# A change to a kernel

A Trainium2 kernel in raw Bass. Each change is traced through the code before it is run; then its result is given, and at the end why.

## The inputs

From the reference program:

~~~python
kernel_name = 'mk_prb_d1_jaxref_r8_6bd542'
~~~

The reference program's inputs, by name, type and shape:

~~~text
L0_attn_x: float32 [8, 512, 128]
L0_attn_delta: float32 [128, 2, 1]
L0_attn_alpha: float32 [128, 2, 1]
L0_attn_beta: float32 [128, 2, 1]
L0_attn_gamma: float32 [128, 2]
L0_attn_omega: float32 [128]
L0_ffn_Wg: float32 [4, 128, 4]
L0_ffn_bg: float32 [4, 4]
L0_ffn_W1: float32 [4, 128, 512]
L0_ffn_b1: float32 [4, 512]
L0_ffn_W2: float32 [4, 512, 128]
L0_ffn_b2: float32 [4, 128]
~~~

## The kernel

This version passes the check below.

~~~python
from contextlib import ExitStack
import concourse.bass as bass
from concourse import mybir
F32 = mybir.dt.float32
F32R = mybir.dt.float32r
I32 = mybir.dt.int32
ALU = mybir.AluOpType
ACT = mybir.ActivationFunctionType
AX_X = mybir.AxisListType.X
def ema_and_routed_ffn_kernel(nc, x, delta, alpha, beta, gamma, omega, Wg, bg, W1, b1, W2, b2, out):
    B, T, H = x.shape
    R, _, E = Wg.shape
    F = W1.shape[2]
    N = delta.shape[1]
    P = 128
    FC = F // P
    STEPS = E * FC
    TILES = T // P
    NTILES = B * TILES
    PAIRS = B // 2
    SLOTS = B * R
    LAG = 3
    ZR = 4
    YR = 2
    TR = 4
    CH = B * T // (SLOTS // 2)
    HALVES = T // CH
    LN_EPS = 1e-05
    RSQRT_MAGIC = 0x5F3759DF
    NEWTON = 3
    EARLY = 2
    PER_SLOT = 2
    INTAKE_SLOTS = (B - EARLY) * TILES // PER_SLOT
    EMA_SCALE = (1.0 / N) ** 0.5
    ROWS = E * FC + E + 1
    assert INTAKE_SLOTS % 2 == 0 and EARLY == 2
    assert H == P and T == 512 and SLOTS % 2 == 0 and HALVES == 2 and STEPS == 16
    HI_ON_DVE = (3, 12)
    GATE_T_AT = 13
    TANH_AT = 12
    EARLY_T_AT = 1
    HI_ON_ACT = [j for j in range(STEPS) if j not in HI_ON_DVE]
    x_v = x.rearrange("b (t p) h -> b p t h", p=P)
    out_v = out.rearrange("b (t p) h -> b p t h", p=P)
    with ExitStack() as ctx:
        def sb(name, shape, dt=F32):
            return ctx.enter_context(nc.sbuf_tensor(name, shape, dt))
        def sem(name):
            return ctx.enter_context(nc.semaphore(name))
        x_tok = sb("x_tok", [P, NTILES, H])
        xn_early = sb("xn_early", [P, EARLY, TILES, H])
        xn_pair = sb("xn_pair", [P, PER_SLOT, H])
        xn_T = sb("xn_T", [P, B * T])
        state = sb("state", [P, B * T])
        attn_T = sb("attn_T", [P, B * T])
        w1_raw = sb("w1_raw", [P, E, F])
        w2_raw = sb("w2_raw", [P, E, FC, H])
        w1_hi = sb("w1_hi", [P, E, F], F32R)
        w1_lo = sb("w1_lo", [P, E, F], F32R)
        w2_hi = sb("w2_hi", [P, E, FC, H], F32R)
        w2_lo = sb("w2_lo", [P, E, FC, H], F32R)
        wg_raw = sb("wg_raw", [P, R, E])
        wg_split = sb("wg_split", [P, R, 2, E], F32R)
        bg_bc = sb("bg_bc", [P, R, E])
        rows = sb("rows", [ROWS, P])
        cols = sb("cols", [P, ROWS])
        cur_hi = sb("cur_hi", [P, 2, T], F32R)
        cur_lo = sb("cur_lo", [P, 2, T], F32R)
        h_hi = sb("h_hi", [P, ZR, T], F32R)
        h_lo = sb("h_lo", [P, ZR, T], F32R)
        lg = sb("lg", [P, TILES, E])
        top1 = sb("top1", [P, TILES])
        beats = sb("beats", [P, TILES, E, E])
        ties = sb("ties", [P, TILES, E, E])
        rank = sb("rank", [P, TILES, E])
        half_sel = sb("half_sel", [P, TILES, E])
        below = sb("below", [P, TILES, E])
        below_sel = sb("below_sel", [P, TILES, E])
        gap = sb("gap", [P, TILES])
        gate_arg = sb("gate_arg", [P, TILES, E])
        gate_tanh = sb("gate_tanh", [P, TILES, E])
        gate_w = sb("gate_w", [P, E, TILES])
        gate_T = sb("gate_T", [E * TILES, P])
        gate_rows = nc.dram_tensor("gate_rows", [E, T], F32, kind="Internal").ap()
        gate_bc = sb("gate_bc", [P, 2, E, T])
        weighted = sb("weighted", [P, TR, T])
        ident = sb("ident", [P, P])
        lower = sb("lower", [P, E, E])
        bn = sb("bn", [P, NTILES, 6])
        mv = sb("mv", [P, NTILES, 2])
        var_eps = sb("var_eps", [P, NTILES])
        half_bits = sb("half_bits", [P, NTILES], I32)
        newton = sb("newton", [P, NTILES])
        rstd = sb("rstd", [P, NTILES])
        ema_in = sb("ema_in", [P, 4, N])
        ema_e = sb("ema_e", [P, 2, N])
        ema_s = sb("ema_s", [P, 2, N])
        ema_pa = sb("ema_pa", [P, N])
        ema_q = sb("ema_q", [P, N])
        ema_c = sb("ema_c", [P, 3, N])
        omega_half = sb("omega_half", [P, 1])
        q_tab = sb("q_tab", [P, N, T])
        zeros = sb("zeros", [P, T])
        ema = sb("ema", [P, N, 1 + CH])
        pre = sb("pre", [P, CH])
        pre_tanh = sb("pre_tanh", [P, CH])
        warm = sb("warm", [P, 1])
        z = ctx.enter_context(nc.psum_tensor("z", [P, ZR, T], F32))
        y = ctx.enter_context(nc.psum_tensor("y", [P, YR, T], F32))
        misc = ctx.enter_context(nc.psum_tensor("misc", [P, 2, T], F32))
        b1_col = cols[:, 0:E * FC]
        b2_col = cols[:, E * FC:E * FC + E]
        omega_col = cols[:, E * FC + E:ROWS]
        x_in = [sem(f"x_in{b}") for b in range(EARLY + 1)]
        w1_in = [sem(f"w1_in{e}") for e in range(E)]
        w2_in = [sem(f"w2_in{e}") for e in range(E)]
        rows_in = sem("rows_in")
        gate_in = sem("gate_in")
        ema_coef_in = sem("ema_coef_in")
        ema_out_in = sem("ema_out_in")
        out_done = sem("out_done")
        consts = sem("consts")
        stats = sem("stats")
        rstd_step = sem("rstd_step")
        xn_ready = sem("xn_ready")
        intake_xn = sem("intake_xn")
        intake_psum = sem("intake_psum")
        intake_T = sem("intake_T")
        intake_state = sem("intake_state")
        xnT_psum = sem("xnT_psum")
        xnT_ready = sem("xnT_ready")
        state_ready = sem("state_ready")
        cols_psum = sem("cols_psum")
        cols_ready = sem("cols_ready")
        w_hi = sem("w_hi")
        w_lo = sem("w_lo")
        wg_ready = sem("wg_ready")
        ema_exp = sem("ema_exp")
        ema_chain = sem("ema_chain")
        q_ready = sem("q_ready")
        z_full = sem("z_full")
        gelu_done = sem("gelu_done")
        hi_act = sem("hi_act")
        hi_dve = sem("hi_dve")
        lo_done = sem("lo_done")
        y_full = sem("y_full")
        combined = sem("combined")
        added = sem("added")
        cur_hi_ready = sem("cur_hi_ready")
        cur_ready = sem("cur_ready")
        lg_psum = sem("lg_psum")
        gate_step = sem("gate_step")
        gap_done = sem("gap_done")
        tanh_done = sem("tanh_done")
        gate_ready = sem("gate_ready")
        gateT_psum = sem("gateT_psum")
        gateT_ready = sem("gateT_ready")
        rows_out = sem("rows_out")
        bc_in = [sem(f"bc_in{e}") for e in range(E)]
        ema_step = sem("ema_step")
        pre_tanh_done = sem("pre_tanh_done")
        final_T = sem("final_T")
        final_psum = sem("final_psum")
        final_ready = sem("final_ready")
        GATE_STEPS = 12
        EMA_STEPS = 7
        def wait(eng, s, value):
            if not isinstance(value, int) or value > 0:
                eng.wait_ge(s, value)
        def block_of(k, parity):
            turn = (k - parity) // 2
            return 2 * (turn // R) + parity, turn % R
        def tokens(b, size=T):
            return bass.ds(b * size, size)
        def intake_tokens(k):
            return bass.ds((EARLY * TILES + PER_SLOT * (k - 1)) * P, PER_SLOT * P)
        def run_slots(eng, slot):
            slot(0, 0, first=True)
            with eng.Fori(0, INTAKE_SLOTS // 2) as i:
                slot(2 * i + 1, 1, intake=True)
                slot(2 * i + 2, 0, intake=True)
            with eng.Fori(INTAKE_SLOTS // 2, SLOTS // 2 - 1) as i:
                slot(2 * i + 1, 1)
                slot(2 * i + 2, 0)
            slot(SLOTS - 1, 1, last=True)
        block = ctx.enter_context(nc.Block())
        @block.sync
        def _(sp):
            def load_x(b):
                sp.dma_start(x_tok[:, b * TILES:(b + 1) * TILES, :], x_v[b]).then_inc(x_in[b], 16)
            def load_w2(e):
                sp.dma_start(w2_raw[:, e], W2[e].rearrange("(c p) h -> p c h", p=P)).then_inc(w2_in[e], 16)
            load_x(0)
            load_w2(0)
            load_x(1)
            for e in range(1, E):
                sp.dma_start(w1_raw[:, e], W1[e]).then_inc(w1_in[e], 16)
                load_w2(e)
            sp.wait_ge(rows_in, 48)
            sp.dma_start(x_tok[:, EARLY * TILES:NTILES, :].rearrange("p (b t) h -> p b t h", t=TILES),
                         x[EARLY:B].rearrange("b (t p) h -> p b t h", p=P)).then_inc(x_in[EARLY], 16)
            count_regs = [sp.alloc_register(f"count{n}") for n in range(4)]
            def broadcast_gate(k, parity):
                counts = (k + 1, 16 * k, E * (k - 1), 16 * (k + 1))
                if not isinstance(k, int):
                    for register, count in zip(count_regs, counts):
                        sp.reg_mov(register, count)
                    counts = [sp.snap(register) for register in count_regs]
                transposed, last_in, used, in_dram = counts
                sp.wait_ge(gateT_ready, transposed)
                if not isinstance(k, int) or k > 0:
                    for e in range(E):
                        sp.wait_ge(bc_in[e], last_in)
                sp.dma_start(gate_rows.rearrange("e (t p) -> (e t) p", p=P), gate_T[:]).then_inc(rows_out, 16)
                if not isinstance(k, int) or k > 1:
                    sp.wait_ge(combined, used)
                sp.wait_ge(rows_out, in_dram)
                for e in range(E):
                    sp.dma_start(gate_bc[:, parity, e, :],
                                 gate_rows[e].partition_broadcast(P)).then_inc(bc_in[e], 16)
            broadcast_gate(0, 0)
            broadcast_gate(1, 1)
            with sp.Fori(1, SLOTS // 2) as i:
                broadcast_gate(2 * i, 0)
                broadcast_gate(2 * i + 1, 1)
            for b in range(B):
                sp.wait_ge(final_ready, b + 1)
                sp.dma_start(out_v[b], x_tok[:, b * TILES:(b + 1) * TILES, :]).then_inc(out_done, 16)
            sp.wait_ge(out_done, 16 * B)
        @block.gpsimd
        def _(pool):
            start_reg = pool.alloc_register("start_reg")
            pool.memset(ident[:], 0.0).then_inc(consts, 1)
            pool.wait_ge(consts, 1)
            pool.affine_select(out=ident[:], in_=ident[:], compare_op=ALU.not_equal, fill=1.0, base=0,
                               pattern=[[-1, P]], channel_multiplier=1).then_inc(consts, 1)
            pool.dma_start(wg_raw[:], Wg.rearrange("r h e -> h r e")).then_inc(gate_in, 16)
            pool.dma_start(bg_bc[:].rearrange("p r e -> p (r e)"),
                           bg.rearrange("r e -> (r e)").partition_broadcast(P)).then_inc(gate_in, 16)
            pool.dma_start(ema_in[:, 2, :], beta.rearrange("d n o -> d (n o)")).then_inc(ema_out_in, 16)
            pool.dma_start(ema_in[:, 3, :], gamma).then_inc(ema_out_in, 16)
            pool.memset(lower[:], 0.0).then_inc(consts, 1)
            pool.wait_ge(consts, 3)
            pool.affine_select(out=lower[:], in_=lower[:], compare_op=ALU.is_ge, fill=1.0, base=0,
                               pattern=[[-1, E], [1, E]], channel_multiplier=0).then_inc(consts, 1)
            pool.memset(zeros[:], 0.0).then_inc(consts, 1)
            def tokens_after_wait(b):
                if isinstance(b, int):
                    return tokens(b)
                pool.reg_mov(start_reg, b * T)
                return bass.ds(pool.snap(start_reg, min_val=0, max_val=(B - 1) * T), T)
            def split_state(k, b, parity):
                pool.wait_ge(cur_hi_ready, k + 1)
                at = tokens_after_wait(b)
                pool.tensor_tensor(cur_lo[:, parity, :], state[:, at],
                                   cur_hi[:, parity, :].bitcast(F32), ALU.subtract).then_inc(cur_ready, 1)
            for e in range(E):
                pool.wait_ge(w_hi, 2 * e + 1)
                pool.tensor_tensor(w1_lo[:, e], w1_raw[:, e], w1_hi[:, e].bitcast(F32),
                                   ALU.subtract).then_inc(w_lo, 1)
                pool.wait_ge(w_hi, 2 * e + 2)
                pool.tensor_tensor(w2_lo[:, e], w2_raw[:, e], w2_hi[:, e].bitcast(F32),
                                   ALU.subtract).then_inc(w_lo, 1)
            def scan_multiplier():
                pool.wait_ge(consts, 5)
                pool.wait_ge(q_ready, 1)
                for n in range(N):
                    pool.tensor_scalar(q_tab[:, n, :], zeros[:], ema_q[:, n:n + 1], None, ALU.add).then_inc(consts, 1)
                pool.wait_ge(consts, 5 + N)
                pool.memset(q_tab[:, :, 0:1], 0.0).then_inc(q_ready, 1)
            def slot(k, parity, first=False, last=False, intake=False):
                b, _ = block_of(k, parity)
                if not first:
                    prev, _ = block_of(k - 1, 1 - parity)
                    pool.wait_ge(combined, E * k)
                    pool.wait_ge(added, E * k - 1)
                    at = tokens_after_wait(prev)
                    pool.tensor_tensor(state[:, at], state[:, at], weighted[:, E - 1, :],
                                       ALU.add).then_inc(added, 1)
                if not last:
                    nxt, _ = block_of(k + 1, 1 - parity)
                    split_state(k + 1, nxt, 1 - parity)
                if first:
                    scan_multiplier()
                for e in range(E - 1):
                    if e == 2 and intake:
                        pool.wait_ge(intake_T, k)
                        pool.reg_mov(start_reg, (EARLY * TILES + PER_SLOT * (k - 1)) * P)
                        at = bass.ds(pool.snap(start_reg, min_val=0, max_val=(B * T - PER_SLOT * P)), PER_SLOT * P)
                        pool.tensor_copy(state[:, at], xn_T[:, at]).then_inc(intake_state, 1)
                    if last and e >= 1:
                        pool.wait_ge(ema_step, EMA_STEPS * HALVES * (B - 1) + 1)
                        for f in range(0, B // 2) if e == 1 else range(B // 2, B - 1):
                            pool.wait_ge(added, E * k)
                            pool.tensor_tensor(state[:, tokens(f)], state[:, tokens(f)], attn_T[:, tokens(f)],
                                               ALU.add).then_inc(final_T, 1)
                    pool.wait_ge(combined, E * k + e + 1)
                    wait(pool, added, E * k + e)
                    at = tokens_after_wait(b)
                    pool.tensor_tensor(state[:, at], state[:, at], weighted[:, e, :],
                                       ALU.add).then_inc(added, 1)
            run_slots(pool, slot)
            pool.wait_ge(ema_step, EMA_STEPS * (SLOTS // 2) + 1)
            pool.wait_ge(added, E * SLOTS - 1)
            pool.tensor_tensor(state[:, tokens(B - 1)], state[:, tokens(B - 1)], attn_T[:, tokens(B - 1)],
                               ALU.add).then_inc(added, 1)
        @block.scalar
        def _(act):
            act.dma_start(w1_raw[:, 0], W1[0]).then_inc(w1_in[0], 16)
            for n, v in enumerate((delta, alpha)):
                act.dma_start(ema_in[:, n, :], v.rearrange("d n o -> d (n o)")).then_inc(ema_coef_in, 16)
            act.dma_start(rows[0:E * FC, :], b1.rearrange("e (c p) -> (e c) p", p=P)).then_inc(rows_in, 16)
            act.dma_start(rows[E * FC:E * FC + E, :], b2).then_inc(rows_in, 16)
            act.dma_start(rows[E * FC + E:ROWS, :], omega.rearrange("(o p) -> o p", o=1)).then_inc(rows_in, 16)
            def split_weights_hi(e):
                act.wait_ge(w1_in[e], 16)
                nc.scalar.copy(w1_hi[:, e], w1_raw[:, e]).then_inc(w_hi, 1)
                act.wait_ge(w2_in[e], 16)
                nc.scalar.copy(w2_hi[:, e], w2_raw[:, e]).then_inc(w_hi, 1)
            def early_T(b):
                act.wait_ge(xnT_psum, b + 1)
                if b == 0:
                    act.wait_ge(cur_ready, 1)
                nc.scalar.copy(xn_T[:, tokens(b)], y[:, b, :]).then_inc(xnT_ready, 1)
                nc.scalar.copy(state[:, tokens(b)], y[:, b, :]).then_inc(state_ready, 1)
            split_weights_hi(0)
            act.wait_ge(ema_coef_in, 16 * 2)
            nc.scalar.activation(ema_e[:], ema_in[:, 0:2, :], ACT.Exp, scale=-1.0).then_inc(ema_exp, 1)
            act.wait_ge(consts, 2)
            nc.scalar.activation(warm[:], ident[:, 0:1], ACT.Gelu_apprx_tanh)
            act.wait_ge(cols_psum, 1)
            nc.scalar.copy(cols[:], misc[:, 0, 0:ROWS]).then_inc(cols_ready, 1)
            split_weights_hi(1)
            early_T(0)
            def gate_tanh_of(k):
                act.wait_ge(gate_step, GATE_STEPS * (k + 1))
                nc.scalar.activation(gate_tanh[:], gate_arg[:], ACT.Tanh).then_inc(tanh_done, 1)
            def slot(k, parity, first=False, last=False, intake=False):
                for j in range(STEPS):
                    act.wait_ge(z_full, STEPS * k + j + 1)
                    nc.scalar.activation(z[:, j % ZR, :], z[:, j % ZR, :], ACT.Gelu_apprx_tanh,
                                         bias=b1_col[:, j:j + 1]).then_inc(gelu_done, 1)
                    if j == 11 and parity == 1:
                        c = (k - 1) // 2
                        act.wait_ge(ema_step, EMA_STEPS * (c + 1))
                        nc.scalar.activation(pre_tanh[:], pre[:], ACT.Tanh).then_inc(pre_tanh_done, 1)
                    if j == TANH_AT and not last:
                        gate_tanh_of(k + 1)
                    if j in HI_ON_ACT:
                        act.wait_ge(gelu_done, STEPS * k + j + 1)
                        nc.scalar.copy(h_hi[:, j % ZR, :], z[:, j % ZR, :]).then_inc(hi_act, 1)
                    if first and j == 0:
                        gate_tanh_of(0)
                    if first and j in (1, 4):
                        split_weights_hi(2 if j < 4 else 3)
                    if first and j == EARLY_T_AT + 1:
                        early_T(1)
            act.wait_ge(cols_ready, 1)
            run_slots(act, slot)
        @block.vector
        def _(dve):
            def ln_stats(b):
                t0 = b * TILES
                def sums():
                    dve.wait_ge(x_in[min(b, EARLY)], 16)
                    for t in range(t0, t0 + TILES):
                        ins = dve.bn_stats(bn[:, t, :], x_tok[:, t, :])
                    ins.then_inc(stats, 1)
                def moments():
                    dve.wait_ge(stats, 2 * b + 1)
                    for t in range(t0, t0 + TILES):
                        ins = dve.bn_aggr(mv[:, t, :], bn[:, t, :])
                    ins.then_inc(stats, 1)
                return [sums, moments]
            def ln_rsqrt(b0, b1, n0):
                at = slice(b0 * TILES, b1 * TILES)
                def add_eps():
                    dve.wait_ge(stats, 2 * b1)
                    dve.tensor_scalar(var_eps[:, at], mv[:, at, 1], LN_EPS, None, ALU.add).then_inc(rstd_step, 1)
                def half():
                    dve.wait_ge(rstd_step, n0 + 1)
                    dve.tensor_scalar(half_bits[:, at], var_eps[:, at].bitcast(I32), 1, None,
                                      ALU.logical_shift_right).then_inc(rstd_step, 1)
                def guess():
                    dve.wait_ge(rstd_step, n0 + 2)
                    dve.tensor_scalar(rstd[:, at].bitcast(I32), half_bits[:, at], -1.0, float(RSQRT_MAGIC),
                                      ALU.mult, ALU.add).then_inc(rstd_step, 1)
                def newton_step(i):
                    n = n0 + 3 + 3 * i
                    def square():
                        dve.wait_ge(rstd_step, n)
                        dve.scalar_tensor_tensor(out=newton[:, at], in0=rstd[:, at], scalar=-0.5, in1=rstd[:, at],
                                                 op0=ALU.mult, op1=ALU.mult).then_inc(rstd_step, 1)
                    def times_var():
                        dve.wait_ge(rstd_step, n + 1)
                        dve.tensor_tensor(newton[:, at], newton[:, at], var_eps[:, at],
                                          ALU.mult).then_inc(rstd_step, 1)
                    def update():
                        dve.wait_ge(rstd_step, n + 2)
                        dve.scalar_tensor_tensor(out=rstd[:, at], in0=newton[:, at], scalar=1.5, in1=rstd[:, at],
                                                 op0=ALU.add, op1=ALU.mult).then_inc(rstd_step, 1)
                    return [square, times_var, update]
                return [add_eps, half, guess] + [op for i in range(NEWTON) for op in newton_step(i)]
            RSQRT_STEPS = 3 + 3 * NEWTON
            def ln_apply(b):
                dve.wait_ge(rstd_step, RSQRT_STEPS * (b + 1))
                for t in range(TILES):
                    n = b * TILES + t
                    ins = dve.tensor_scalar(xn_early[:, b, t, :], x_tok[:, n, :], mv[:, n, 0:1],
                                            rstd[:, n:n + 1], ALU.subtract, ALU.mult)
                ins.then_inc(xn_ready, 1)
            for op in ln_stats(0) + ln_rsqrt(0, 1, 0):
                op()
            ln_apply(0)
            dve.wait_ge(gate_in, 32)
            dve.tensor_copy(wg_split[:, :, 0, :], wg_raw[:]).then_inc(wg_ready, 1)
            dve.wait_ge(wg_ready, 1)
            dve.tensor_tensor(wg_split[:, :, 1, :], wg_raw[:], wg_split[:, :, 0, :].bitcast(F32),
                              ALU.subtract).then_inc(wg_ready, 1)
            dve.wait_ge(xnT_psum, 1)
            dve.tensor_copy(cur_hi[:, 0, :], y[:, 0, :]).then_inc(cur_hi_ready, 1)
            dve.wait_ge(cur_hi_ready, 1)
            dve.tensor_tensor(cur_lo[:, 0, :], y[:, 0, :], cur_hi[:, 0, :].bitcast(F32),
                              ALU.subtract).then_inc(cur_ready, 1)
            def ema_coefficients():
                dve.wait_ge(ema_exp, 1)
                dve.wait_ge(ema_out_in, 32)
                dve.tensor_scalar(ema_s[:], ema_e[:], 1.0, None, ALU.add).then_inc(ema_chain, 1)
                dve.wait_ge(ema_chain, 1)
                dve.reciprocal(ema_e[:], ema_s[:]).then_inc(ema_chain, 1)
                dve.wait_ge(ema_chain, 2)
                dve.tensor_tensor(ema_pa[:], ema_e[:, 0, :], ema_e[:, 1, :], ALU.mult).then_inc(ema_chain, 1)
                dve.wait_ge(ema_chain, 3)
                dve.tensor_scalar(ema_q[:], ema_pa[:], -1.0, 1.0, ALU.mult, ALU.add).then_inc(q_ready, 1)
                dve.tensor_tensor(ema_c[:, 0, :], ema_e[:, 0, :], ema_in[:, 2, :], ALU.mult).then_inc(ema_chain, 1)
                dve.tensor_scalar(ema_c[:, 1, :], ema_in[:, 3, :], EMA_SCALE, 0.5, ALU.mult,
                                  ALU.mult).then_inc(ema_chain, 1)
                dve.wait_ge(ema_chain, 5)
                dve.tensor_tensor(ema_c[:, 2, :], ema_c[:, 0, :], ema_c[:, 1, :], ALU.mult).then_inc(ema_chain, 1)
                dve.wait_ge(cols_ready, 1)
                dve.tensor_scalar(omega_half[:], omega_col, 0.5, None, ALU.mult).then_inc(ema_chain, 1)
            def gate_ops(k, rnd):
                g0 = GATE_STEPS * k
                def logits_a():
                    dve.wait_ge(lg_psum, k + 1)
                    bias = bg_bc[:, bass.ds(rnd, 1), :].broadcast_to([P, TILES, E])
                    dve.tensor_tensor(lg[:], lg_ps[:, :, 0, :], bias, ALU.add).then_inc(gate_step, 1)
                def logits_b():
                    dve.wait_ge(gate_step, g0 + 1)
                    dve.tensor_tensor(lg[:], lg_ps[:, :, 1, :], lg[:], ALU.add).then_inc(gate_step, 1)
                def top():
                    dve.wait_ge(gate_step, g0 + 2)
                    dve.tensor_reduce(top1[:], lg[:], AX_X, ALU.max).then_inc(gate_step, 1)
                def rank_beats():
                    other = lg[:].unsqueeze(2).broadcast_to([P, TILES, E, E])
                    mine = lg[:].unsqueeze(3).broadcast_to([P, TILES, E, E])
                    dve.tensor_tensor(beats[:], other, mine, ALU.is_gt).then_inc(gate_step, 1)
                def rank_ties():
                    other = lg[:].unsqueeze(2).broadcast_to([P, TILES, E, E])
                    mine = lg[:].unsqueeze(3).broadcast_to([P, TILES, E, E])
                    dve.tensor_tensor(ties[:], other, mine, ALU.is_equal).then_inc(gate_step, 1)
                def rank_low_ties():
                    dve.wait_ge(gate_step, g0 + 5)
                    dve.tensor_tensor(ties[:], ties[:], lower[:].unsqueeze(1).broadcast_to([P, TILES, E, E]),
                                      ALU.mult).then_inc(gate_step, 1)
                def rank_all():
                    dve.wait_ge(gate_step, g0 + 6)
                    dve.tensor_tensor(beats[:], beats[:], ties[:], ALU.add).then_inc(gate_step, 1)
                def ranks():
                    dve.wait_ge(gate_step, g0 + 7)
                    dve.tensor_reduce(rank[:], beats[:], AX_X, ALU.add).then_inc(gate_step, 1)
                def distance():
                    dve.tensor_tensor(below[:], lg[:], top1[:].unsqueeze(2).broadcast_to([P, TILES, E]),
                                      ALU.subtract).then_inc(gate_step, 1)
                def selected():
                    dve.wait_ge(gate_step, g0 + 8)
                    dve.tensor_scalar(half_sel[:], rank[:], 2.0, 0.5, ALU.is_lt, ALU.mult).then_inc(gate_step, 1)
                def selected_distance():
                    dve.wait_ge(gate_step, g0 + 10)
                    dve.tensor_tensor(below_sel[:], below[:], half_sel[:], ALU.mult).then_inc(gate_step, 1)
                def distance_of_two():
                    dve.wait_ge(gate_step, g0 + 11)
                    dve.tensor_reduce(gap[:], below_sel[:], AX_X, ALU.add).then_inc(gap_done, 1)
                def softmax_arg():
                    dve.wait_ge(gap_done, k + 1)
                    dve.tensor_tensor(gate_arg[:], below[:], gap[:].unsqueeze(2).broadcast_to([P, TILES, E]),
                                      ALU.subtract).then_inc(gate_step, 1)
                return [[logits_a, logits_b], [top, rank_beats, rank_ties], [rank_low_ties, rank_all],
                        [ranks, distance, selected], [selected_distance, distance_of_two, softmax_arg]]
            def gate_weights(k):
                dve.wait_ge(tanh_done, k + 1)
                dve.scalar_tensor_tensor(out=gate_w[:].rearrange("p e t -> p t e"), in0=gate_tanh[:], scalar=1.0,
                                         in1=half_sel[:], op0=ALU.add, op1=ALU.mult).then_inc(gate_ready, 1)
            def gate_T_copy(k):
                dve.wait_ge(gateT_psum, k + 1)
                wait(dve, rows_out, 16 * k)
                dve.tensor_copy(gate_T[:], misc[0:E * TILES, 0, 0:P]).then_inc(gateT_ready, 1)
            lg_ps = misc[:, 1, 0:TILES * 2 * E].rearrange("p (t s e) -> p t s e", t=TILES, s=2)
            for op in ln_stats(1):
                op()
            dve.wait_ge(consts, 4)
            first_gate = [op for ops in gate_ops(0, 0) for op in ops]
            second_rsqrt = ln_rsqrt(1, 2, RSQRT_STEPS)
            by_turns = [op for pair in zip(first_gate, second_rsqrt) for op in pair]
            by_turns += first_gate[len(second_rsqrt):] + second_rsqrt[len(first_gate):]
            before_slots = 26
            for op in by_turns[:before_slots]:
                op()
            def split_state_hi(k, b, parity):
                dve.tensor_copy(cur_hi[:, parity, :], state[:, tokens(b)]).then_inc(cur_hi_ready, 1)
            def combine(k, e, parity):
                dve.wait_ge(y_full, E * k + e + 1)
                dve.wait_ge(bc_in[e], 16 * (k + 1))
                if e < E - 1 or isinstance(k, int):
                    wait(dve, added, E * k + e + 1 - TR)
                dve.scalar_tensor_tensor(out=weighted[:, e, :], in0=y[:, e % YR, :], scalar=b2_col[:, e:e + 1],
                                         in1=gate_bc[:, parity, e, :], op0=ALU.add,
                                         op1=ALU.mult).then_inc(combined, 1)
            dve.memset(ema[:, :, 0:1], 0.0).then_inc(ema_step, 1)
            def attention(c):
                s0 = EMA_STEPS * c + 1
                chunk = tokens(c, CH)
                half = tokens(c % HALVES, CH)
                def scan(n):
                    def op():
                        dve.wait_ge(q_ready, 2)
                        dve.wait_ge(ema_step, s0)
                        dve.tensor_tensor_scan(ema[:, n, 1:1 + CH], q_tab[:, n, half], xn_T[:, chunk],
                                               ema[:, n, 0:1], ALU.mult, ALU.add).then_inc(ema_step, 1)
                    return op
                def residual():
                    dve.tensor_scalar(pre[:], xn_T[:, chunk], omega_half[:], None, ALU.mult).then_inc(ema_step, 1)
                def carry():
                    dve.wait_ge(ema_step, s0 + 2)
                    dve.tensor_copy(ema[:, :, 0:1], ema[:, :, CH:CH + 1]).then_inc(ema_step, 1)
                def mix(n):
                    def op():
                        dve.wait_ge(ema_step, s0 + 4 + n)
                        dve.scalar_tensor_tensor(out=pre[:], in0=ema[:, n, 1:1 + CH], scalar=ema_c[:, 2, n:n + 1],
                                                 in1=pre[:], op0=ALU.mult, op1=ALU.add).then_inc(ema_step, 1)
                    return op
                def silu():
                    dve.wait_ge(pre_tanh_done, c + 1)
                    dve.scalar_tensor_tensor(out=attn_T[:, chunk], in0=pre_tanh[:], scalar=1.0, in1=pre[:],
                                             op0=ALU.add, op1=ALU.mult).then_inc(ema_step, 1)
                return [[scan(0)], [scan(1)], [residual, carry], [mix(0)], [mix(1)], [silu]]
            def slot(k, parity, first=False, last=False, intake=False):
                extra = {}
                if first:
                    for b in range(EARLY, B):
                        extra.setdefault(b - 1 + b // 2, []).append(ln_stats(b)[0])
                        extra.setdefault(b + b // 2, []).append(ln_stats(b)[1])
                    rsqrt_ops = ln_rsqrt(EARLY, B, RSQRT_STEPS * EARLY)
                    for n in range(4):
                        extra.setdefault(12 + n, []).extend(rsqrt_ops[3 * n:3 * n + 3])
                    extra[0] = by_turns[before_slots:] + [lambda: ln_apply(1)]
                    extra.setdefault(0, []).insert(0, lambda: gate_weights(0))
                    extra.setdefault(1, []).insert(0, lambda: gate_T_copy(0))
                    extra[2].append(ema_coefficients)
                if last:
                    for b in range(B - 1):
                        extra.setdefault(min(10 + b, 15), []).append(lambda b=b: final_add(b))
                if not last:
                    nxt, rnd = block_of(k + 1, 1 - parity)
                    def next_state():
                        if first:
                            dve.wait_ge(state_ready, 2)
                        else:
                            dve.wait_ge(added, E * k)
                            dve.wait_ge(z_full, STEPS * k)
                        split_state_hi(k + 1, nxt, 1 - parity)
                    extra.setdefault(3, []).append(next_state)
                    for n, ops in enumerate(gate_ops(k + 1, rnd)):
                        extra.setdefault(6 + n, []).extend(ops)
                    extra.setdefault(13, []).append(lambda: gate_weights(k + 1))
                    extra.setdefault(15, []).append(lambda: gate_T_copy(k + 1))
                if intake:
                    tile = EARLY * TILES + PER_SLOT * (k - 1)
                    def intake_apply():
                        if parity == 1:
                            dve.wait_ge(rstd_step, RSQRT_STEPS * (EARLY + 1))
                        for t in range(PER_SLOT):
                            ins = dve.tensor_scalar(xn_pair[:, t, :], x_tok[:, bass.ds(tile + t, 1), :],
                                                    mv[:, bass.ds(tile + t, 1), 0], rstd[:, bass.ds(tile + t, 1)],
                                                    ALU.subtract, ALU.mult)
                        ins.then_inc(intake_xn, 1)
                    def intake_copy():
                        dve.wait_ge(intake_psum, k)
                        dve.tensor_scalar(xn_T[:, intake_tokens(k)], misc[:, 1, 0:PER_SLOT * P], 1.0, None,
                                          ALU.mult).then_inc(intake_T, 1)
                    extra.setdefault(4, []).append(intake_apply)
                    extra.setdefault(11, []).append(intake_copy)
                if parity == 1:
                    for j, ops in zip((0, 2, 3, 5, 8, 14), attention((k - 1) // 2)):
                        extra.setdefault(j, []).extend(ops)
                for j in range(STEPS):
                    if j in HI_ON_DVE:
                        dve.wait_ge(gelu_done, STEPS * k + j + 1)
                        dve.tensor_copy(h_hi[:, j % ZR, :], z[:, j % ZR, :]).then_inc(hi_dve, 1)
                        n = HI_ON_DVE.index(j)
                        dve.wait_ge(hi_dve, len(HI_ON_DVE) * k + n + 1)
                    else:
                        dve.wait_ge(hi_act, len(HI_ON_ACT) * k + HI_ON_ACT.index(j) + 1)
                    dve.tensor_tensor(h_lo[:, j % ZR, :], z[:, j % ZR, :], h_hi[:, j % ZR, :].bitcast(F32),
                                      ALU.subtract).then_inc(lo_done, 1)
                    if j == 1 and not first:
                        combine(k - 1, E - 1, 1 - parity)
                    if j % FC == 2 and j > FC:
                        combine(k, j // FC - 1, parity)
                    for op in extra.get(j, []):
                        op()
            def final_add(b):
                dve.wait_ge(final_psum, b + 1)
                xs = x_tok[:, b * TILES:(b + 1) * TILES, :].rearrange("p t h -> p (t h)")
                src = misc[:, b % 2, :] if b < B - 1 else z[:, 0, :]
                dve.tensor_tensor(xs, src, xs, ALU.add).then_inc(final_ready, 1)
            run_slots(dve, slot)
            combine(SLOTS - 1, E - 1, 1)
            dve.wait_ge(combined, E * SLOTS)
            dve.wait_ge(added, E * SLOTS)
            dve.tensor_tensor(state[:, tokens(B - 1)], state[:, tokens(B - 1)], weighted[:, E - 1, :],
                              ALU.add).then_inc(final_T, 1)
            final_add(B - 1)
        @block.tensor
        def _(pe):
            pe.wait_ge(consts, 2)
            def warm_up(count):
                for _ in range(count):
                    pe.transpose(z[:, ZR - 1, 0:P], ident[:], ident[:])
            def early_transpose(b):
                pe.wait_ge(xn_ready, b + 1)
                for t in range(TILES):
                    ins = pe.transpose(y[:, b, t * P:(t + 1) * P], xn_early[:, b, t, :], ident[:])
                ins.then_inc(xnT_psum, 1)
            def intake_transpose(k):
                pe.wait_ge(intake_xn, k)
                pe.wait_ge(gate_step, GATE_STEPS * (k + 1) + 2)
                for t in range(PER_SLOT):
                    ins = pe.transpose(misc[:, 1, t * P:(t + 1) * P], xn_pair[:, t, :], ident[:])
                ins.then_inc(intake_psum, 1)
            def final_transpose(b):
                pe.wait_ge(final_T, b + 1)
                if 2 <= b < B - 1:
                    pe.wait_ge(final_ready, b - 1)
                dst = misc[:, b % 2, :] if b < B - 1 else z[:, 0, :]
                for t in range(TILES):
                    ins = pe.transpose(dst[:, t * P:(t + 1) * P],
                                       state[:, b * T + t * P:b * T + (t + 1) * P], ident[:])
                ins.then_inc(final_psum, 1)
            def logits(k, rnd, parity):
                pe.wait_ge(cur_ready, k + 1)
                if isinstance(k, int) and k == 0:
                    pe.wait_ge(wg_ready, 2)
                for t in range(TILES):
                    w = wg_split[:, bass.ds(rnd, 1), :, :].rearrange("p r s e -> p (r s e)")
                    dst = misc[:, 1, t * 2 * E:(t + 1) * 2 * E]
                    pe.matmul(dst, cur_hi[:, parity, t * P:(t + 1) * P], w, start=True, stop=False)
                    ins = pe.matmul(dst, cur_lo[:, parity, t * P:(t + 1) * P], w, start=False, stop=True)
                ins.then_inc(lg_psum, 1)
            def gate_transpose(k):
                pe.wait_ge(gate_ready, k + 1)
                if isinstance(k, int) and k == 0:
                    pe.wait_ge(cols_ready, 1)
                else:
                    pe.wait_ge(gateT_ready, k)
                pe.transpose(misc[0:E * TILES, 0, 0:P], gate_w[:].rearrange("p e t -> p (e t)"),
                             ident[:]).then_inc(gateT_psum, 1)
            def up(j, parity):
                e, c = divmod(j, FC)
                hi, lo = (w[:, e, c * P:(c + 1) * P] for w in (w1_hi, w1_lo))
                dst = z[:, j % ZR, :]
                pe.matmul(dst, hi, cur_hi[:, parity, :], start=True, stop=False)
                pe.matmul(dst, hi, cur_lo[:, parity, :], start=False, stop=False)
                pe.matmul(dst, lo, cur_hi[:, parity, :], start=False, stop=True).then_inc(z_full, 1)
            def down(k, j):
                e, c = divmod(j, FC)
                pe.wait_ge(lo_done, STEPS * k + j + 1)
                if c == 0:
                    wait(pe, combined, E * k + e + 1 - YR)
                hi, lo = (w[:, e, c, :] for w in (w2_hi, w2_lo))
                dst = y[:, e % YR, :]
                pe.matmul(dst, hi, h_hi[:, j % ZR, :], start=(c == 0), stop=False)
                pe.matmul(dst, hi, h_lo[:, j % ZR, :], start=False, stop=False)
                ins = pe.matmul(dst, lo, h_hi[:, j % ZR, :], start=False, stop=(c == FC - 1))
                if c == FC - 1:
                    ins.then_inc(y_full, 1)
            warm_up(40)
            pe.wait_ge(rows_in, 48)
            pe.transpose(misc[:, 0, 0:ROWS], rows[:], ident[0:ROWS, 0:ROWS]).then_inc(cols_psum, 1)
            early_transpose(0)
            warm_up(8)
            logits(0, 0, 0)
            pe.wait_ge(w_lo, 1)
            for j in range(LAG):
                up(j, 0)
            pe.wait_ge(state_ready, 1)
            def slot(k, parity, first=False, last=False, intake=False):
                for j in range(STEPS):
                    if first and (j + LAG) % FC == 0 and j + LAG < STEPS:
                        pe.wait_ge(w_lo, 2 * ((j + LAG) // FC) + 1)
                    if first and j % FC == 0:
                        pe.wait_ge(w_lo, 2 * (j // FC) + 2)
                    if first and j == FC:
                        pe.wait_ge(state_ready, EARLY)
                    if j + LAG < STEPS:
                        up(j + LAG, parity)
                    elif not last:
                        up(j + LAG - STEPS, 1 - parity)
                    down(k, j)
                    if first and j == EARLY_T_AT:
                        gate_transpose(0)
                        early_transpose(1)
                    if j == 5 and not last:
                        logits(k + 1, block_of(k + 1, 1 - parity)[1], 1 - parity)
                    if j == 7 and intake:
                        intake_transpose(k)
                    if j == GATE_T_AT and not last:
                        gate_transpose(k + 1)
                    if last and j >= 9:
                        final_transpose(j - 9)
            run_slots(pe, slot)
            final_transpose(B - 1)
_INS = ['L0_attn_x', 'L0_attn_delta', 'L0_attn_alpha', 'L0_attn_beta', 'L0_attn_gamma', 'L0_attn_omega',
        'L0_ffn_Wg', 'L0_ffn_bg', 'L0_ffn_W1', 'L0_ffn_b1', 'L0_ffn_W2', 'L0_ffn_b2']
_OUTS = [((8, 512, 128), 'float32')]
def kernel(**inputs):
    import numpy as _np
    import concourse.bacc as _bacc
    from concourse import mybir as _mybir
    from concourse.bass_utils import run_bass_kernel_spmd as _run
    nc = _bacc.Bacc("TRN2", target_bir_lowering=False, num_devices=1)
    arrays, args = {}, []
    for name in _INS:
        a = _np.ascontiguousarray(inputs[name])
        arrays[f"in_{name}_dram"] = a
        args.append(nc.dram_tensor(f"in_{name}_dram", a.shape, _mybir.dt.from_np(a.dtype), kind="ExternalInput").ap())
    for i, (shape, dtype) in enumerate(_OUTS):
        dt = _mybir.dt.from_np(_np.dtype(dtype))
        args.append(nc.dram_tensor(f"out_{i}_dram", shape, dt, kind="ExternalOutput").ap())
    ema_and_routed_ffn_kernel(nc, *args)
    r = _run(nc, [arrays], core_ids=[0])
    got = tuple(r.results[0][f"out_{i}_dram"] for i in range(len(_OUTS)))
    return got[0]
~~~

## The check

Each version is built for the chip and then run in the instruction-level simulator with its race detector on. The run must end, and the outputs must be finite and agree with the reference within bounds. A version can fail by a data race, a semaphore race, a deadlock, NaN or inf, wrong values, a read of memory that it has not written, or a refusal by the build. The simulator fills memory that was never written with NaN and refuses most reads of bytes that still belong to an earlier tile.

## Change 1, to the kernel above

~~~diff
--- before.py
+++ after.py
@@ -351,7 +351,7 @@
                         nc.scalar.copy(h_hi[:, j % ZR, :], z[:, j % ZR, :]).then_inc(hi_act, 1)
                     if first and j == 0:
                         gate_tanh_of(0)
-                    if first and j in (1, 4):
+                    if first and j in (2, 4):
                         split_weights_hi(2 if j < 4 else 3)
                     if first and j == EARLY_T_AT + 1:
                         early_T(1)
@@ -503,7 +503,7 @@
             second_rsqrt = ln_rsqrt(1, 2, RSQRT_STEPS)
             by_turns = [op for pair in zip(first_gate, second_rsqrt) for op in pair]
             by_turns += first_gate[len(second_rsqrt):] + second_rsqrt[len(first_gate):]
-            before_slots = 26
+            before_slots = 18
             for op in by_turns[:before_slots]:
                 op()
             def split_state_hi(k, b, parity):
@@ -555,7 +555,7 @@
                         extra.setdefault(12 + n, []).extend(rsqrt_ops[3 * n:3 * n + 3])
                     extra[0] = by_turns[before_slots:] + [lambda: ln_apply(1)]
                     extra.setdefault(0, []).insert(0, lambda: gate_weights(0))
-                    extra.setdefault(1, []).insert(0, lambda: gate_T_copy(0))
+                    extra.setdefault(2, []).insert(0, lambda: gate_T_copy(0))
                     extra[2].append(ema_coefficients)
                 if last:
                     for b in range(B - 1):
~~~

### Trace

1. The hunks, in order.
 - Hunk 1 moves `split_weights_hi(2)` on the scalar queue from j = 1 to j = 2 of the first slot. It touches w1_hi[:, 2], w2_hi[:, 2] and `w_hi`.
 - Hunk 2 lowers `before_slots` from 26 to 18. It divides `by_turns` between the code ahead of the slots and `extra[0]`. It touches rank, half_sel, below, below_sel, gap, gate_arg, newton, rstd, var_eps, `gate_step`, `gap_done` and `rstd_step`.
 - Hunk 3 moves `gate_T_copy(0)` from `extra[1]` to the head of `extra[2]`. It touches gate_T, misc bank 0 and `gateT_ready`.

2. Hunk 1: does the later split starve anyone? For e = 2 gpsimd waits `w_hi` 5 and 6. The tensor queue waits `w_lo` for 2*2+1 = 5 when (j + 3) % 4 == 0 and (j + 3) // 4 == 2, so at j = 5. Ahead of the split, the scalar queue at j = 2 needs only `z_full` 3, `ema_step`-free work and its own `gelu_done`; the split itself waits `w1_in[2]` and `w2_in[2]`. Tile z 2 comes from the pre-slot `up` calls, which are not gated on e = 2. After the split, `early_T(1)` follows in the same j. The increments of `w_hi` keep their order 0, 1, 2, 3 per expert. Nothing circular comes from this hunk itself.

3. Hunk 2, the counts. `gate_ops(0, 0)` gives groups of 2 + 3 + 2 + 3 + 3 = 13 operations. `ln_rsqrt` gives 3 + 9 = 12. The zip makes 24 entries and the tail one more, so `by_turns` has 25. With 26, every entry ran before the slots and the slice left for `extra[0]` was empty. With 18, nine pairs run first:
 - gate operations 0 to 8: logits_a, logits_b, top, rank_beats, rank_ties, rank_low_ties, rank_all, ranks, distance;
 - rsqrt operations 0 to 8.
 The seven left are selected, rsqrt 9, selected_distance, rsqrt 10, distance_of_two, rsqrt 11 and softmax_arg.

4. `gate_step` after the first part: each of gate operations 0 to 8 increments it once, so it stands at 9. The remaining three increments are in selected (10), selected_distance (11) and softmax_arg (12); distance_of_two increments `gap_done`. This agrees with `GATE_STEPS = 12`.

5. Where do the seven run relative to their consumer? The lines are `extra[0] = by_turns[before_slots:] + [lambda: ln_apply(1)]` and then `extra.setdefault(0, []).insert(0, lambda: gate_weights(0))`. The insert is at index 0, so the list becomes gate_weights(0), selected, rsqrt 9, selected_distance, rsqrt 10, distance_of_two, rsqrt 11, softmax_arg, ln_apply(1). For parity 0 no attention work is added there.

6. The first trip on the vector queue at j = 0: `dve.wait_ge(hi_act, 1)`, then h_lo. The scalar queue supplies `hi_act` because its copy for j = 0 precedes `gate_tanh_of(0)`. The vector queue then meets `gate_weights(0)`, whose first line is `dve.wait_ge(tanh_done, k + 1)`, a wait for 1.

7. Who raises `tanh_done`? Only `gate_tanh_of`, which first does `act.wait_ge(gate_step, GATE_STEPS * (k + 1))`, 12 for k = 0. The counter stands at 9, and only vector operations queued behind the blocked wait can raise it. The Trainium skill's VectorE/ScalarE account (PSUM page) calls these queues strict FIFO, so softmax_arg cannot pass the wait. Both sides block: vector on `tanh_done` ≥ 1, scalar on `gate_step` ≥ 12.

8. Could another engine break the cycle? gpsimd, sync and tensor never increment `gate_step` or `tanh_done`. Tensor stops in its turn: `gate_transpose(0)` waits `gate_ready` 1, which gate_weights would give. `ln_apply(1)` is also behind the block, so `xn_ready` stays at 1.

9. Hunk 3, taken alone: tensor issues `gate_transpose(0)` after `down(0, 1)`, and the copy at j = 2 waits `gateT_psum` 1. The next writer of misc bank 0 is `gate_transpose(1)` at j = 13, held by `gateT_ready` 1. Sync merely sees `gateT_ready` later. `extra[2]` already exists, since b = 2 gives key 2 - 1 + 1 = 2. This move closes cleanly, though it is never reached.

10. Is anything worse met before the block? The nine pairs ahead of the slots keep their old order and waits, and no operand changed, so no earlier race or build refusal appears in the printed lines. The cycle of steps 6 and 7 depends on no timing and arises in slot 0 on every schedule. The forecast is a hang, with vector and scalar each waiting on the other.

Verdict before the run: it deadlocks (chance of passing: 2 in 100).

### Result

The version deadlocked.

~~~text
DeadlockException: Deadlock detected!
simulate(): machine quiescent with 40 timeline(s) still parked — deadlock:
  core 0 I-1306: parked on SemWait { wait: SyncWait { sync_type: semaphore, id: 148, ant_name: Some("tanh_done"), wait_mode: sem_ge_imm, wait_value: Some(1), wait_reg: None }, receive_overhead_ns: 7 }
  core 0 I-197: parked on SemWait { wait: SyncWait { sync_type: semaphore, id: 129, ant_name: Some("w_hi"), wait_mode: sem_ge_imm, wait_value: Some(5), wait_reg: None }, receive_overhead_ns: 35 }
[cut]
~~~

## Why change 1 failed

Another version passed the same check. Against the failing version:

~~~diff
--- before.py
+++ after.py
@@ -349,7 +349,7 @@
                     if j in HI_ON_ACT:
                         act.wait_ge(gelu_done, STEPS * k + j + 1)
                         nc.scalar.copy(h_hi[:, j % ZR, :], z[:, j % ZR, :]).then_inc(hi_act, 1)
-                    if first and j == 0:
+                    if first and j == 1:
                         gate_tanh_of(0)
                     if first and j in (2, 4):
                         split_weights_hi(2 if j < 4 else 3)
@@ -503,7 +503,7 @@
             second_rsqrt = ln_rsqrt(1, 2, RSQRT_STEPS)
             by_turns = [op for pair in zip(first_gate, second_rsqrt) for op in pair]
             by_turns += first_gate[len(second_rsqrt):] + second_rsqrt[len(first_gate):]
-            before_slots = 18
+            before_slots = 14
             for op in by_turns[:before_slots]:
                 op()
             def split_state_hi(k, b, parity):
@@ -554,7 +554,7 @@
                     for n in range(4):
                         extra.setdefault(12 + n, []).extend(rsqrt_ops[3 * n:3 * n + 3])
                     extra[0] = by_turns[before_slots:] + [lambda: ln_apply(1)]
-                    extra.setdefault(0, []).insert(0, lambda: gate_weights(0))
+                    extra.setdefault(1, []).insert(0, lambda: gate_weights(0))
                     extra.setdefault(2, []).insert(0, lambda: gate_T_copy(0))
                     extra[2].append(ema_coefficients)
                 if last:
~~~

The vector queue waits for a value that only its own later instructions can bring about. With `before_slots = 18`, nine gate operations run ahead of the slots and leave `gate_step` at 9. The other three increments (`selected`, `selected_distance`, `softmax_arg`) fall into `extra[0]`. There `extra.setdefault(0, []).insert(0, lambda: gate_weights(0))` puts the consumer in front of them.

It waits `tanh_done` ≥ 1, the wait the message shows for I-1306. `gate_tanh_of(0)` first needs `gate_step` ≥ 12. The gpsimd wait on `w_hi` ≥ 5 (I-197) follows: scalar, likely held in `gate_tanh_of(0)` at j = 0, never reaches `split_weights_hi(2)`.

The same insert stands in the first kernel, where `before_slots = 26` covered all 25 entries of `by_turns`, so `softmax_arg` was already issued.

The repair's `extra.setdefault(1, []).insert(0, lambda: gate_weights(0))` cures it: all of `extra[0]` is issued first. The third hunk would suffice for this cycle by the code; that variant was not run. The deciding rule comes from the code's waits plus the PSUM page's strict FIFO for vector and scalar queues. A chip would hang as well, by that same rule; not run.

The trace in hindsight. The forecast was right. Steps 5 to 7 decided it, and the message confirms the `tanh_done` wait of 1. Step 8 is false in "Tensor stops in its turn: `gate_transpose(0)` waits `gate_ready` 1": vector blocks in the j = 0 extras with `lo_done` at 1, so tensor stops earlier, in `down(0, 1)`, which waits `lo_done` ≥ 2 and stands before `gate_transpose(0)`. The cycle is unaffected. The recounts of 25 entries, 7 left over and `gate_step` at 9 hold. Step 9's claim that the move of `gate_T_copy(0)` closes cleanly is borne out in the simulator, since the passing version keeps that line at `extra[2]`; the same holds for step 2's claim about the later `split_weights_hi(2)`. No step rested on left-out lines.

To carry over. When a split point moves list entries from a prologue into a slot's work list, check that no consumer inserted at the head of that list waits, through another engine, on an increment from the moved entries.
